# A change to a kernel

A Trainium2 kernel in raw Bass. Each change is traced through the code before it is run; then its result is given, and at the end why.

## The inputs

From the reference program:

~~~python
kernel_name = 'mk_recurrent_d1_jaxref_r8_8d5eb6'
~~~

The reference program's inputs, by name, type and shape:

~~~text
L0_attn_hidden_states: float32 [2, 1024, 512]
L0_attn_W_in: float32 [2048, 512]
L0_attn_conv_w: float32 [1024, 4]
L0_attn_conv_b: float32 [1024]
L0_attn_W_x: float32 [64, 1024]
L0_attn_W_dt: float32 [1024, 32]
L0_attn_b_dt: float32 [1024]
L0_attn_A_log: float32 [1024, 16]
L0_attn_D: float32 [1024]
L0_attn_W_out: float32 [512, 1024]
L0_ffn_gate_w: float32 [512, 8]
L0_ffn_expert_w: float32 [8, 512, 512]
~~~

## The kernel

This version passes the check below. Parts that the changes do not touch are left out, as marked.

~~~python
from contextlib import ExitStack
import concourse.bass as bass
from concourse import mybir
F32 = mybir.dt.float32
I32 = mybir.dt.int32
ALU = mybir.AluOpType
ACT = mybir.ActivationFunctionType
AX_X = mybir.AxisListType.X
P = 128
BATCH, SEQ, H = 2, 1024, 512
D_IN, N, K, R, E = 1024, 16, 4, 32, 8
TOK = BATCH * SEQ
TC = 512
NCH = TOK // TC
PER_ROW = SEQ // TC
NT = D_IN // P
HK = H // P
TT = TC // P
NG = 4
NQ = N // NG
CH = P // NG
NR = P // CH
UNITS = NR * NQ
# ... lines 24 to 26 left out
LNEXP, SILU = "natural_log_exp_and_others", "silu_and_others"
TILES = NCH * NT
QUADS = NQ * TILES
RING = 4
REP = 16 * NR
RT = SEQ // P
SLOTS = 2 * RT + E - 1
ROWS = SLOTS * P
# ... lines 35 to 40 stand in the diff
    return SLOT_STEPS.get(NT * (c % PER_ROW) + t, (None, None))
def early_x(c, t):
    return EARLY_X.get(t) if c < NCH - 1 else None
# ... lines 44 to 47 left out
def on_pool(m):
    return m % NQ in POOL_QUADS.get(m // NQ % (PER_ROW * NT), ())
def dve_pairs(m):
    return m - pool_pairs(m)
def kept_states(m):
    c, rest = divmod(m, NQ * NT)
    kept = 2 * NQ * NT * ((c + 1) // 2)
    return kept + (2 * rest if c % PER_ROW < PER_ROW - 1 else 0)
def scan_moe(nc, x, wx_in, wg_in, wdt_in, wxp, wring, gate_w, means, a_log, conv_w, conv_b, d_skip,
             token_ids, route_consts, bc_dram, rep_rows, xn_rows, xnT_rows, order, slot_rows, s_rows, out):
    with ExitStack() as ctx:
# ... lines 59 to 62 left out
        def sem(name):
            return ctx.enter_context(nc.semaphore(name))
        xnT = sb("xnT", 2, HK, TC)
        w_out = sb("w_out", NT, H)
        drive = sb("drive", RING, NR, TC)
        rep = sb("rep", 2, NR, 2, TC)
        w_ring = sb("w_ring", 2, HK, H)
        w_x = sb("w_x", HK, P)
        w_g = sb("w_g", HK, P)
        w_dt = sb("w_dt", NT, P)
        w_ssm = sb("w_ssm", NT, SSM)
        w_gate = sb("w_gate", HK, CH)
        mean_w = sb("mean_w", SSM)
        eps = sb("eps", 1)
        xy = sb("xy", 2, NT, TC)
        gate = sb("gate", TC)
        moe = sb("moe", TT, H)
        b_all, c_all = sb("b_all", NQ, TC), sb("c_all", NQ, TC)
        x_pad = sb("x_pad", TC + K - 1)
        halo = sb("halo", NT, K - 1)
        no_halo = sb("no_halo", K - 1)
        t_e, t_w, t_l = sb("t_e", TC), sb("t_w", TC), sb("t_l", TC)
        dtu = sb("dtu", 2, TC)
        dt, u = dtu[:, 0, :], dtu[:, 1, :]
        dt_in = sb("dt_in", TC)
        x_slot = sb("x_slot", H)
        xT_slot = sb("xT_slot", HK, P)
# ... lines 90 to 93 left out
        cw, cb, dsk = sb("cw", NT * K), sb("cb", NT), sb("dsk", NT)
# ... lines 95 to 100 left out
        e_row = sb("e_row", BATCH * SLOTS, dtype=I32)
        slot_tok = sb("slot_tok", BATCH * SLOTS, dtype=I32)
        spare = [moe[:, i, :] for i in range(TT)]
        ident_i, stats, mv = spare[0][:, 0:P], spare[1][:, 0:96], spare[1][:, 96:128]
        stats, mv = stats.rearrange("p (k f) -> p k f", f=6), mv.rearrange("p (k f) -> p k f", f=2)
        nv, nl, nr, nt_, m1 = (spare[1][:, 128 + 16 * k:144 + 16 * k] for k in range(5))
        logit, rank, cmp_ = (spare[2][:, 128 * k:128 * (k + 1)].rearrange("p (t e) -> p t e", e=E) for k in range(3))
        first, both, pos = (spare[0][:, 128 * k:128 * (k + 1)].rearrange("p (t e) -> p t e", e=E) for k in (1, 2, 3))
        ahead, sel = (spare[1][:, 128 * k:128 * (k + 1)].rearrange("p (t e) -> p t e", e=E) for k in (2, 3))
        count, tiles, tile0, tile1 = (spare[2][:, 384 + 16 * k:400 + 16 * k].rearrange("p (b e) -> p b e", e=E)
                                      for k in range(4))
        consts = spare[3][:, 0:2 * P + SLOTS]
        before, ones, slot_no = consts[:, 0:P], consts[:, P:2 * P], consts[:, 2 * P:2 * P + SLOTS]
        r1, r2, e1, e2, e_no = (spare[3][:, lo:lo + n] for lo, n in ((288, 16), (304, 16), (320, 16), (336, 16), (352, BATCH * SLOTS)))
        logit_T, past = res, res[:, 0:BATCH * SLOTS * E].rearrange("p (b j e) -> p b j e", j=SLOTS, e=E)
        x_in = rep[:, :, :, :, :].rearrange("p a r k t -> p (a r k) t")
        x_w = drive[:, 0:2, :, :].rearrange("p s r t -> p (s r) t")
        later_xnT = xy[:, 1, :, :].rearrange("p (c k) t -> p c k t", k=HK)
        second = [x_slot[:, :], xT_slot[:, :, :].rearrange("p k m -> p (k m)"), y_slot[:, :], res[:, :]]
# ... lines 120 to 126 stand in the diff
            return (x_ps[:, :], dt_ps[:, :], f_ps[:, :], sc[:, 0, :])[i]
        def gate_bank(c, t):
            return x_ps if t == NT - 1 and c < NCH - 1 else dt_ps
        def residual(c, i):
# ... lines 131 to 136 stand in the diff
        s_wx, s_wg = sem("s_wx"), sem("s_wg")
        s_wdt = sem("s_wdt")
        s_dtu = sem("s_dtu")
        s_wr = [sem(f"s_wr{s}") for s in range(2)]
        s_bc0 = sem("s_bc0")
        s_b = [sem(f"s_b{q}") for q in range(NQ)]
        s_c = [sem(f"s_c{q}") for q in range(NQ)]
        s_rep = [sem(f"s_rep{a}") for a in range(2)]
        s_wo = sem("s_wo")
# ... lines 146 to 154 left out
        xn_ok = sem("xn_ok")
        tr_mm, tr_ev = sem("tr_mm"), sem("tr_ev")
        lgT_mm, lgT_ok, lg_mm = sem("lgT_mm"), sem("lgT_ok"), sem("lg_mm")
        lg_d, lg_e = sem("lg_d"), sem("lg_e")
        pick_ok, pos_mm = sem("pick_ok"), sem("pos_mm")
        slot_ok, prob_ok = sem("slot_ok"), sem("prob_ok")
        tok_zero = sem("tok_zero")
        s_zero, s_xn = sem("s_zero"), sem("s_xn")
        s_scat, s_list = [sem(f"s_scat{b}") for b in range(BATCH)], sem("s_list")
# ... lines 164 to 169 left out
        x_mm, x_ev = sem("x_mm"), sem("x_ev")
        pad_ok, tap_ok, halo_ok = sem("pad_ok"), sem("tap_ok"), sem("halo_ok")
        conv_ok, x_ok = sem("conv_ok"), sem("x_ok")
# ... lines 173 to 178 left out
        decay_ok, drive_ok, scan_ok = sem("decay_ok"), sem("drive_ok"), sem("scan_ok")
# ... lines 180 to 186 left out
        x_t = x.rearrange("(n p) h -> n p h", p=P)
        out_t = out.rearrange("(n p) h -> n p h", p=P)
        w_rows = wring.rearrange("e p k m -> (e p) k m")
        block = ctx.enter_context(nc.Block())
        def column(t, q, r):
            return t * UNITS + q * NR + r
        def low_done(eng, m):
            if on_pool(m):
# ... lines 195 to 205 stand in the diff
            for dst, src in ((a_neg[:, :], a_log), (w_ssm[:, :, :], wxp), (w_gate[:, :, :], gate_w),
                             (cw[:, :], conv_w), (cb[:, :], conv_b), (dsk[:, :], d_skip),
                             (mean_w[0:SSM, :], means), (tok_ids[:, :], token_ids),
                             (consts[:, :], route_consts)):
                sp.dma_start(dst, src).then_inc(s_const, 16)
            for g in range(1, NCH):
                for i in range(TT):
                    sp.dma_start(x_in[:, g * TT + i, :], x_t[g * TT + i]).then_inc(s_x[g], 16)
# ... lines 214 to 217 left out
            def load_w_x(j):
                if j > NT:
                    sp.wait_ge(x_mm, j)
# ... lines 221 to 225 left out
            for b in range(BATCH):
                sp.dma_start(order[b].rearrange("(p j) o -> p (j o)", p=P),
                             slot_tok[:, SLOTS * b:SLOTS * (b + 1)]).then_inc(s_zero, 16)
            for k in range(16):
                sp.wait_ge(xn_ok, k + 1)
                sp.dma_start(xn_rows[P * k:P * (k + 1), :], x_in[:, k, :]).then_inc(s_xn, 16)
            for c in range(2, NCH):
                sp.wait_ge(tr_ev, TT * (c + 1))
                sp.dma_start(xnT_rows[c - 2], later_xnT[:, c - 2, :, :]).then_inc(s_stage, 16)
            def load_order(b):
                sp.wait_ge(s_scat[b], 16 * 2 * RT)
# ... lines 237 to 239 left out
            def load_expert(b, j):
# ... lines 241 to 244 left out
                row = sp.value_load(e_row[0:1, SLOTS * b + j:SLOTS * b + j + 1], min_val=0, max_val=P * (E - 1))
# ... lines 246 to 249 left out
                sp.dma_start(xnT[:, c % 2, :, :], xnT_rows[c - 2]).then_inc(s_xnT, 16)
            def spread(k):
# ... lines 252 to 258 stand in the diff
                                 rows.broadcast_to([CH, NG, 2 * TC])).then_inc(s_rep[k % 2], 16)
            def store_rows(c):
                sp.wait_ge(dtin_ok, c + 1)
                sp.dma_start(bc_dram[c], dt_in[R:R + 2 * N, :]).then_inc(s_bc0, 16)
            def spread_rows(c, q, k, dst, done):
                rows = bc_dram[c, k:k + N, :].rearrange("(o g q) t -> q o g t", o=1, q=NQ)[q]
                sp.dma_start(dst[:, q, :], rows.broadcast_to([CH, NG, TC])).then_inc(done[q], 16)
            def spread_b(c, q):
# ... lines 267 to 273 stand in the diff
                    m = NQ * (NT * c - 1) + q
                    low_done(sp, m)
# ... lines 276 to 284 left out
                sp.wait_ge(s_keep, 16 * TT * (b + 1))
                sp.dma_start(w_ring[:, 0, :, :], s_rows[b].rearrange("(i p) h -> p i h", p=P)).then_inc(s_s, 16)
# ... lines 287 to 293 stand in the diff
                    sp.wait_ge(o_add, TT * c)
                sp.dma_start(w_ring[:, 1, :, :], rows).then_inc(s_res[c], 16)
            store_rows(0)
            for q in range(NQ):
                spread_b(0, q)
            sp.wait_ge(s_xn, 16 * 16)
            sp.wait_ge(tr_mm, 16)
# ... lines 301 to 312 stand in the diff
                    load_residual(c - 1)
                if chunk_end:
                    store_rows(c + 1)
                    for q in range(NQ):
# ... lines 317 to 360 left out
        def _(pool):
# ... lines 362 to 366 left out
            def put_in_order(b, lo, hi):
                for k in range(RT * b + lo, RT * b + hi):
# ... lines 369 to 374 stand in the diff
                m = SLOTS * b + j
                if b and j == 0:
# ... lines 377 to 383 left out
            def gather_pairs(c, lo, hi):
                b = c // PER_ROW
                if lo == 0:
# ... lines 387 to 389 left out
                for i in range(lo, hi):
# ... lines 391 to 396 left out
            def drives(m):
                n, q = divmod(m, NQ)
                if n >= TILES:
                    return
# ... lines 401 to 407 stand in the diff
                pool.tensor_tensor(drive[:, m % RING, :, :], rep[:, n % 2, :, 1, :],
                                   b_all[:, q:q + 1, :].broadcast_to([P, NR, TC]), ALU.mult).then_inc(drive_ok, 1)
            def low_products(m):
                n, q = divmod(m, NQ)
# ... lines 412 to 414 left out
                pool.wait_ge(scan_ok, NR * m + 2)
# ... lines 416 to 419 left out
                pool.tensor_tensor(drive[:, m % RING, 0:2, :], drive[:, m % RING, 0:2, :],
                                   c_all[:, q:q + 1, :].broadcast_to([P, 2, TC]), ALU.mult).then_inc(pool_ok, 1)
            def add_residual(c, i):
                k = TT * c + i
# ... lines 424 to 434 stand in the diff
                b, even = c // PER_ROW, c % PER_ROW == 0
                first_slot, second_slot = slots_at(c, t)
                after_odd, after_even = c and even and t == 0, not even and t == NT - 2
                added = c - 1 if (c and even and t == 1) or (not even and t == NT - 1) else None
                drives(NQ * n + 2)
                low_products(NQ * n)
# ... lines 441 to 466 stand in the diff
                    if not even:
                        add_residual(added, 3)
# ... lines 469 to 471 left out
            for i in range(TT):
                add_residual(NCH - 1, i)
# ... lines 474 to 479 stand in the diff
                ins.then_inc(act_link, 1)
                act.wait_ge(act_link, links[0])
            def copy_transposed(tiles):
                for k in tiles:
                    act.wait_ge(tr_mm, k + 1)
                    c, j = divmod(k, TT)
                    to = xnT[:, c, :, :] if c < 2 else later_xnT[:, c - 2, :, :]
                    act.copy(to[:, :, P * j:P * (j + 1)],
# ... lines 488 to 505 stand in the diff
                act.activation(xy[:, c % 2, t, :], xy[:, c % 2, t, :], ACT.Silu).then_inc(x_ok, 1)
            act.wait_ge(ln_v, 1)
            link(act.activation(nl[:, 0:TT], nv[:, 0:TT], ACT.Ln))
            act.activation(nr[:, 0:TT], nl[:, 0:TT], ACT.Exp, scale=-0.5).then_inc(ln_r, 1)
            act.wait_ge(s_const, 16 * 9)
# ... lines 511 to 532 stand in the diff
                    act.wait_ge(dt_ok, k)
                act.activation(t_e[:, :], dt_ps[:, :], ACT.Abs).then_inc(abs_ok, 1)
                act.wait_ge(abs_ok, k + 1)
                act.activation(t_e[:, :], t_e[:, :], ACT.Exp, scale=-1.0).then_inc(exp_ok, 1)
                act.wait_ge(exp_ok, k + 1)
                act.activation(t_w[:, :], t_e[:, :], ACT.Identity, bias=1.0)
                act.activation(t_l[:, :], t_e[:, :], ACT.Ln, bias=1.0).then_inc(ln_ok, 1)
            def keep_dt(k):
# ... lines 541 to 543 left out
                act.copy(dt, dt_ps[:, :]).then_inc(dt_cp, 1)
            def keep_states(m, h):
                n, q = divmod(m, NQ)
# ... lines 547 to 549 left out
                lo = column(t, q, 2 * h)
                if h == 0 and on_pool(m):
                    last = drive[:, m % RING, 0:2, TC - 1]
                else:
                    last = sc[:, 2 * h:2 * h + 2, TC - 1]
                act.activation(state[:, lo:lo + 2], last, ACT.Copy).then_inc(state_ok, 1)
            def decays(m, h):
                n, q = divmod(m, NQ)
# ... lines 558 to 560 left out
                if m:
                    if h:
                        act.wait_ge(high_ok, m)
                    elif on_pool(m - 1):
                        act.wait_ge(scan_ok, NR * (m - 1) + 2)
# ... lines 566 to 572 left out
                for r in (2 * h, 2 * h + 1):
                    lo = column(t, q, r)
                    act.activation(sc[:, r, :], rep[:, n % 2, r, 0, :], ACT.Exp,
                                   scale=a_neg[:, lo:lo + 1]).then_inc(decay_ok, 1)
            def copy_slot_T(b, j):
# ... lines 578 to 585 left out
                act.copy(xT_slot[:, :, :], f_ps[:, :].rearrange("p (k t) -> p k t", k=HK)).then_inc(xt_ev, 1)
            def copy_slot_y(b, j):
# ... lines 588 to 595 left out
                act.copy(y_slot[:, :], f_ps[:, :]).then_inc(f_ev, 1)
# ... lines 597 to 602 left out
            def copy_out(c, i):
# ... lines 604 to 606 left out
                act.copy(moe[:, i, :], x_ps[:, :]).then_inc(s_ev, 1)
# ... lines 608 to 611 left out
            def keep_rows(k):
                act.wait_ge(dt_cp, k + 1)
                act.wait_ge(dt_ok, k + 1)
                if k >= 2:
                    rep_landed(act, k - 2)
                act.dma_start(rep_rows[k % 2], dtu[:, :, :].rearrange("p k t -> p (k t)")).then_inc(s_dtu, 16)
            def diagonal(n):
                if n:
                    act.wait_ge(skip_mm, n)
                act.activation(diag[:, :], ident[:, :], ACT.Copy, scale=dsk[:, n % NT:n % NT + 1]).then_inc(diag_ok, 1)
# ... lines 622 to 627 left out
            def scale_first(c):
                if c == 0:
                    act.wait_ge(prob_ok, 1)
                for i in range(TT):
                    act.wait_ge(s_pair[i], 16 * 2 * (c + 1))
                    act.activation(moe[:, i, :], moe[:, i, :], ACT.Copy,
                                   scale=p1[:, TT * c + i:TT * c + i + 1]).then_inc(scaled, 1)
            def silu_moe(c, lo, hi):
                act.wait_ge(comb_ok, TT * c + hi)
                act.activation(moe[:, lo:hi, :], moe[:, lo:hi, :], ACT.Silu).then_inc(moe_ok, hi - lo)
# ... lines 638 to 642 left out
            def rms_root(c):
                act.wait_ge(mean_mm, c + 1)
# ... lines 645 to 655 stand in the diff
                c, t = divmod(n, NT)
                m = NQ * n
# ... lines 658 to 672 left out
                if t < NT - 1:
                    keep_rows(n + 1)
# ... lines 675 to 678 left out
                if early is not None:
                    copy_x(NT * (c + 1) + early)
# ... lines 681 to 684 left out
                if chunk_end:
                    keep_rows(n + 1)
                decays(m + 2, 0)
                act.preload_act_table_set(SILU)
                if left is not None:
                    silu_x(NT * (c + 1) + left)
# ... lines 691 to 718 left out
            act.preload_act_table_set(SILU)
# ... lines 720 to 722 left out
        def _(dve):
# ... lines 724 to 728 left out
            def newton(v, r, t):
                link(dve.tensor_tensor(t, v, r, ALU.mult))
                link(dve.tensor_tensor(t, t, r, ALU.mult))
                link(dve.tensor_scalar(t, t, -0.5, 1.5, ALU.mult, ALU.add))
                link(dve.tensor_tensor(r, r, t, ALU.mult))
# ... lines 734 to 737 left out
            def variances(chunks):
                for g in chunks:
                    dve.wait_ge(s_x[g], 16 * TT)
                    for k in range(g * TT, (g + 1) * TT):
                        dve.bn_stats(stats[:, k, :], x_in[:, k, :]).then_inc(dve_link, 1)
                        links[0] += 1
                dve.wait_ge(dve_link, links[0])
                lo, hi = chunks[0] * TT, (chunks[-1] + 1) * TT
                for k in range(lo, hi):
                    dve.bn_aggr(mv[:, k, :], stats[:, k, :]).then_inc(dve_link, 1)
# ... lines 748 to 768 stand in the diff
                    dve.wait_ge(lg_mm, 1)
                    link(dve.tensor_copy(logit[:, :, :].rearrange(per_chunk, j=TT),
                                         sc[:, 3, :].rearrange("p (j c f) -> p c j f", c=NCH, f=CH)[:, :, :, 0:E]))
                    link(dve.tensor_reduce(m1, logit[:, :, :], AX_X, ALU.max))
                    link(dve.memset(rank[:, :, :], 0.0))
                for e in range(lo, hi):
                    if e:
                        dve.tensor_tensor(cmp_[:, :, 0:e], logit[:, :, e:e + 1].broadcast_to([P, 16, e]),
                                          logit[:, :, 0:e], ALU.is_gt).then_inc(dve_link, 1)
                        links[0] += 1
                    dve.tensor_tensor(cmp_[:, :, e:E], logit[:, :, e:e + 1].broadcast_to([P, 16, E - e]),
                                      logit[:, :, e:E], ALU.is_ge).then_inc(dve_link, 1)
                    links[0] += 1
                    dve.wait_ge(dve_link, links[0])
                    link(dve.tensor_tensor(rank[:, :, :], rank[:, :, :], cmp_[:, :, :], ALU.add))
                if hi < E:
                    return
                link(dve.tensor_tensor(logit[:, :, :], logit[:, :, :],
                                       m1.rearrange("p (t o) -> p t o", o=1).broadcast_to([P, 16, E]),
                                       ALU.subtract))
                dve.sem_inc(lg_d, 1)
                link(dve.tensor_scalar(first[:, :, :], rank[:, :, :], 1.0, None, ALU.is_le))
                link(dve.tensor_scalar(both[:, :, :], rank[:, :, :], 2.0, None, ALU.is_le))
                dve.sem_inc(pick_ok, 1)
            def route_rows():
                dve.wait_ge(pos_mm, 1)
                earlier = y_ps[:, 0:128].rearrange("p (t e) -> p t e", e=E)
                in_tile = y_ps[:, 128:256].rearrange("p (b j e) -> p b j e", j=RT, e=E)
                ah = ahead[:, :, :].rearrange(per_row, j=RT)
                link(dve.memset(ahead[:, :, :], 0.0))
                for j in range(1, RT):
                    link(dve.tensor_tensor(ah[:, :, j, :], ah[:, :, j - 1, :], in_tile[:, :, j - 1, :], ALU.add))
                link(dve.tensor_tensor(count[:, :, :], ah[:, :, RT - 1, :], in_tile[:, :, RT - 1, :], ALU.add))
                link(dve.tensor_scalar(tiles[:, :, :], count[:, :, :], 0.0, None, ALU.is_gt))
                for j in range(1, RT):
                    link(dve.scalar_tensor_tensor(out=tiles[:, :, :], in0=count[:, :, :], scalar=float(P * j),
                                                  in1=tiles[:, :, :], op0=ALU.is_gt, op1=ALU.add))
                link(dve.memset(tile0[:, :, :], 0.0))
                for e in range(1, E):
                    link(dve.tensor_tensor(tile0[:, :, e], tile0[:, :, e - 1], tiles[:, :, e - 1], ALU.add))
                link(dve.tensor_tensor(tile1[:, :, :], tile0[:, :, :], tiles[:, :, :], ALU.add))
                link(dve.tensor_tensor(pos[:, :, :], ahead[:, :, :], earlier, ALU.add))
                for b in range(BATCH):
                    link(dve.scalar_tensor_tensor(out=pos[:, RT * b:RT * (b + 1), :],
                                                  in0=tile0[:, b:b + 1, :].broadcast_to([P, RT, E]), scalar=float(P),
                                                  in1=pos[:, RT * b:RT * (b + 1), :], op0=ALU.mult, op1=ALU.add))
                link(dve.tensor_tensor(both[:, :, :], both[:, :, :], first[:, :, :], ALU.subtract))
                for pick, r, row in ((first, r1, row1), (both, r2, row2)):
                    link(dve.tensor_tensor(sel[:, :, :], pick[:, :, :], pos[:, :, :], ALU.mult))
                    link(dve.tensor_reduce(r, sel[:, :, :], AX_X, ALU.add))
                    link(dve.tensor_copy(row[:, :], r))
                for b in range(BATCH):
                    link(dve.tensor_tensor(past[:, b, :, :], tile1[:, b:b + 1, :].broadcast_to([P, SLOTS, E]),
                                           slot_no.rearrange("p (j o) -> p j o", o=1).broadcast_to([P, SLOTS, E]),
                                           ALU.is_le))
                link(dve.tensor_reduce(e_no, past.rearrange("p b j e -> p (b j) e"), AX_X, ALU.add))
                link(dve.tensor_scalar(e_no, e_no, float(E - 1), float(P), ALU.min, ALU.mult))
                link(dve.tensor_copy(e_row[:, :], e_no))
                dve.sem_inc(slot_ok, 1)
            def route_weights():
                dve.wait_ge(lg_e, 1)
                for pick, e_sum in ((first, e1), (both, e2)):
                    link(dve.tensor_tensor(sel[:, :, :], pick[:, :, :], logit[:, :, :], ALU.mult))
# ... lines 832 to 834 left out
                link(dve.tensor_tensor(p1[:, :], e1, r1, ALU.mult))
                dve.tensor_tensor(p2[:, :], e2, r1, ALU.mult).then_inc(prob_ok, 1)
            def convolve(j):
                c, t = divmod(j, NT)
                dve.wait_ge(tap_ok, j + 1)
                if c == 1:
                    dve.wait_ge(s_stage, 16 * (NCH - 2))
                    dve.wait_ge(lgT_mm, 1)
# ... lines 843 to 849 stand in the diff
                        link(tap)
# ... lines 851 to 864 stand in the diff
                link(dve.scalar_tensor_tensor(out=dt_ps[:, :], in0=dt_ps[:, :], scalar=0.0, in1=t_e[:, :],
                                              op0=ALU.max, op1=ALU.add))
                link(dve.scalar_tensor_tensor(out=dt_ps[:, :], in0=t_w[:, :], scalar=-1.0, in1=dt_ps[:, :],
                                              op0=ALU.add, op1=ALU.subtract))
                dve.tensor_tensor(dt_ps[:, :], t_l[:, :], dt_ps[:, :], ALU.subtract).then_inc(sp_ok, 1)
# ... lines 870 to 873 left out
                dve.tensor_tensor(u, dt_ps[:, :], xy[:, c % 2, t, :], ALU.mult).then_inc(dt_ok, 1)
            def scans(m, h):
# ... lines 876 to 882 stand in the diff
                for r in (2 * h, 2 * h + 1):
                    lo = column(t, q, r)
                    to = drive[:, m % RING, r, :] if h == 0 and on_pool(m) else sc[:, r, :]
                    dve.wait_ge(decay_ok, NR * m + r + 1)
                    dve.tensor_tensor_scan(to, sc[:, r, :], drive[:, m % RING, r, :],
                                           state[:, lo:lo + 1] if follows else 0.0,
                                           ALU.mult, ALU.add).then_inc(scan_ok, 1)
            def products(m, h):
                n, q = divmod(m, NQ)
                c, t = divmod(n, NT)
                dve.wait_ge(scan_ok, NR * m + 2 * h + 2)
                if t == 0:
                    dve.wait_ge(s_c[q], 16 * (c + 1))
                dve.tensor_tensor(drive[:, m % RING, 2 * h:2 * h + 2, :], sc[:, 2 * h:2 * h + 2, :],
                                  c_all[:, q:q + 1, :].broadcast_to([P, 2, TC]),
                                  ALU.mult).then_inc(high_ok if h else low_ok, 1)
# ... lines 899 to 905 left out
            def gate_tile(n):
                c, t = divmod(n, NT)
                dve.wait_ge(sum_ok, NQ * (n + 1))
                dve.wait_ge(g_ok, n + 1)
                dve.tensor_tensor(xy[:, c % 2, t, :], y_ps[:, :], gate[:, :], ALU.mult).then_inc(gated, 1)
            def combine(c):
                for i in range(TT):
                    k = TT * c + i
                    dve.wait_ge(scaled, k + 1)
                    dve.scalar_tensor_tensor(out=moe[:, i, :], in0=second[i], scalar=p2[:, k:k + 1], in1=moe[:, i, :],
                                             op0=ALU.mult, op1=ALU.add).then_inc(comb_ok, 1)
            def out_tile(c, i):
# ... lines 918 to 923 left out
                dve.tensor_tensor(moe[:, i, :], s_part, moe[:, i, :], ALU.mult).then_inc(o_mul, 1)
            def rms(c):
                dve.wait_ge(ssm_r, c + 1)
                r, mean, tmp = t_w[0:SSM, :], x_ps[0:SSM, :], t_l[0:SSM, :]
                link(dve.scalar_tensor_tensor(out=mean, in0=mean, scalar=RMS_EPS, in1=r, op0=ALU.add, op1=ALU.mult))
                link(dve.tensor_tensor(mean, mean, r, ALU.mult))
                link(dve.scalar_tensor_tensor(out=tmp, in0=mean, scalar=-3.0, in1=r, op0=ALU.add, op1=ALU.mult))
                if c:
                    dve.wait_ge(s_bc0, 16 * c)
# ... lines 933 to 941 stand in the diff
                early, late = early_x(c, t), late_x(c, t)
                chunk_end = t == NT - 1 and c < NCH - 1
# ... lines 944 to 955 left out
                if early is not None:
                    convolve(NT * (c + 1) + early)
# ... lines 958 to 964 left out
                if late is not None:
                    convolve(NT * (c + 1) + late)
# ... lines 967 to 989 left out
        def _(pe):
            pe.wait_ge(id_ok, 1)
            def transposes(tiles):
                for k in tiles:
                    pe.wait_ge(xn_ok, k + 1)
                    if k >= 2:
                        pe.wait_ge(tr_ev, k - 1)
                    for h in range(HK):
                        last = pe.transpose(sc[:, k % 2, P * h:P * (h + 1)], x_in[:, k, P * h:P * (h + 1)],
                                            ident[:, :])
                    last.then_inc(tr_mm, 1)
            def router_logits():
                for h in range(HK):
                    for c in range(NCH):
                        last = pe.matmul(f_ps[CH * c:CH * (c + 1), :], w_gate[:, h, :],
                                         xn_part(c, h), start=(h == 0), stop=(h == HK - 1))
                last.then_inc(lgT_mm, 1)
            def turn_logits():
                pe.wait_ge(lgT_ok, 1)
                for j in range(TT):
                    last = pe.transpose(sc[:, 3, P * j:P * (j + 1)], logit_T[:, P * j:P * (j + 1)], ident[:, :])
                last.then_inc(lg_mm, 1)
            def count_pairs():
                pe.wait_ge(pick_ok, 1)
                for k, m in enumerate((before, ones)):
                    last = pe.matmul(y_ps[:, P * k:P * (k + 1)], m, both[:, :, :].rearrange("p t e -> p (t e)"),
                                     start=True, stop=True)
                last.then_inc(pos_mm, 1)
            def project_x(j, w):
                c, t = divmod(j, NT)
                for h in range(HK):
                    last = pe.matmul(x_bank(j), w(h), xnT[:, c % 2, h, :],
                                     start=(h == 0), stop=(h == HK - 1))
                last.then_inc(x_mm, 1)
            def next_x(j):
                c, t = divmod(j, NT)
                pe.wait_ge(s_wx, 16 * (j - NT + 1))
                pe.wait_ge(conv_ok, j)
# ... lines 1028 to 1036 left out
            def add_ssm(c, t):
                pe.wait_ge(x_ok, NT * c + t + 1)
                mm = pe.matmul(dt_ps[0:SSM, :], w_ssm[:, t, :], xy[:, c % 2, t, :], start=(t == 0), stop=(t == NT - 1))
                if t == NT - 1:
                    mm.then_inc(ssm_mm, 1)
            def means_of(c):
                pe.wait_ge(sq_ok, c + 1)
                pe.wait_ge(x_ok, NT * (c + 1))
                pe.matmul(x_ps[0:SSM, :], mean_w[0:SSM, :], t_e[0:SSM, :], start=True, stop=True).then_inc(mean_mm, 1)
# ... lines 1046 to 1093 left out
            def skip(n):
# ... lines 1095 to 1098 left out
                pe.matmul(y_ps[:, :], diag[:, :], xy[:, c % 2, t, :], start=True, stop=False).then_inc(skip_mm, 1)
            def sums(m):
                low_done(pe, m)
                pe.wait_ge(high_ok, m + 1)
                for r in range(NR):
                    last = pe.matmul(y_ps[CH * r:CH * (r + 1), :], stack[:, :], drive[:, m % RING, r, :],
                                     start=False, stop=(m % NQ == NQ - 1))
                last.then_inc(sum_ok, 1)
            def out_tile(c, i, lo=0, hi=NT):
                k, b = TT * c + i, c // PER_ROW
                if k == 0:
                    pe.wait_ge(s_wo, 16 * 2)
                pe.wait_ge(gated, NT * c + hi)
# ... lines 1112 to 1123 left out
                elif lo == 0:
# ... lines 1125 to 1130 left out
                    else:
                        low_done(pe, QUADS - 1)
                bank = x_ps[:, :] if c % PER_ROW == 0 else out_bank(c, i)
                for t in range(lo, hi):
                    last = pe.matmul(bank, xy[:, c % 2, t, P * i:P * (i + 1)], w_out[:, t, :],
                                     start=(t == 0), stop=(t == NT - 1))
                if hi == NT:
                    last.then_inc(o_mm, 1)
            transposes(range(TT))
            pe.wait_ge(s_const, 16 * 9)
# ... lines 1141 to 1165 stand in the diff
                m = NQ * n
                b, even = c // PER_ROW, c % PER_ROW == 0
# ... lines 1168 to 1188 left out
                if rms_tile:
                    pe.wait_ge(g_ok, n + 1)
                    for s in range(NT):
                        add_ssm(c + 1, s)
# ... lines 1193 to 1218 left out
def kernel(**inputs):
# ... lines 1220 to 1231 left out
    for lo, count in ((0, R), (R, N), (R + N, N)):
# ... lines 1233 to 1239 left out
    w_out = v["W_out"].T.reshape(2, HK, P, H).transpose(0, 2, 1, 3)
# ... lines 1241 to 1271 left out
~~~

## The check

Each version is built for the chip and then run in the instruction-level simulator with its race detector on. The run must end, and the outputs must be finite and agree with the reference within bounds. A version can fail by a data race, a semaphore race, a deadlock, NaN or inf, wrong values, a read of memory that it has not written, or a refusal by the build. The simulator fills memory that was never written with NaN and refuses most reads of bytes that still belong to an earlier tile. The race detector takes semaphore waits and drains, with what follows from them, as order. Queue order serves between TensorE's matmuls and transposes, except in the row-tile case below; on another engine it does not order a compute instruction's write after an earlier compute instruction's read, whatever the distance. It also counts as data races, when nothing orders them, two engines on one PSUM bank and 32-partition quadrant, reads included; two matmuls from different row tiles of one tiling mode into one bank and quadrant; and two Pool instructions in which different Q7 cores both read or both write the same 16 partitions, the cores being counted from each operand's start partition. A wait on an engine's compute instruction covers its earlier compute instructions. Most reads of SBUF or PSUM bytes last written under another tensor's name are refused, padding included.

## Change 1, to the kernel above

~~~diff
--- before.py
+++ after.py
@@ -35,6 +35,7 @@
 POOL_QUADS = {k: (0, 1, 2) if 1 < k < 14 else () for k in range(16)}
 SLOT_STEPS = {2: (None, 0), 3: (1, 2), 4: (3, 4), 5: (5, 6), 6: (7, 8), 7: (9, 10),
               8: (11, 12), 9: (13, 14), 10: (15, 16), 11: (17, 18), 12: (19, 20), 13: (21, 22)}
+TURNS = {2: range(4, 6), 3: range(6, 8), 4: range(8, 10), 5: range(10, 12), 6: range(12, 14), 7: range(14, 16)}
 EARLY_X = {3: 1, 4: 3, 5: 5, 6: 7}
 LATE_X = {2: 0, 3: 2, 4: 4, 5: 6}
 def slots_at(c, t):
@@ -120,7 +121,11 @@
         sc = ps("sc_ps", NR, TC)
         y_ps, x_ps, dt_ps, f_ps = ps("y_ps", TC), ps("x_ps", TC), ps("dt_ps", TC), ps("f_ps", TC)
         def x_bank(j):
-            return sc[:, 2, :] if j < NT and j % 2 else x_ps[:, :]
+            return (x_ps[:, :], sc[:, 2, :], sc[:, 3, :])[j % 3] if j < NT else x_ps[:, :]
+        def padded(j):
+            if j >= NT or j % 3 == 0:
+                return x_pad[:, :]
+            return drive[:, 1 + j % 3, 0:2, :].rearrange("p r t -> p (r t)")[:, 0:TC + K - 1]
         def out_bank(c, i):
             if c < NCH - 1:
                 return x_ps[:, :] if i % 2 == 0 else f_ps[:, :]
@@ -131,6 +136,7 @@
             return w_ring[:, 1, i, :] if c < NCH - 1 else b_all[:, i, :]
         def xn_part(c, h):
             return xnT[:, c, h, :] if c < 2 else later_xnT[:, c - 2, h, :]
+        first_ok = sem("first_ok")
         s_const = sem("s_const")
         s_x = [sem(f"s_x{g}") for g in range(NCH)]
         s_xw = sem("s_xw")
@@ -195,11 +201,15 @@
                 eng.wait_ge(pool_ok, pool_pairs(m + 1))
             else:
                 eng.wait_ge(low_ok, dve_pairs(m + 1))
+        def drives_done(eng, count):
+            eng.wait_ge(first_ok, 1)
+            if count > 1:
+                eng.wait_ge(drive_ok, count - 1)
         def rep_landed(eng, k):
             eng.wait_ge(s_rep[k % 2], REP * (k // 2 + 1))
         @block.sync
         def _(sp):
-            for i in range(TT):
+            for i in range(TT // 2):
                 sp.dma_start(x_in[:, i, :], x_t[i]).then_inc(s_x[0], 16)
             sp.dma_start(x_w[:, :, :].rearrange("p t (k m) -> p t k m", k=HK),
                          wx_in.rearrange("t p k m -> p t k m")).then_inc(s_xw, 16)
@@ -252,7 +262,7 @@
                 sp.wait_ge(s_dtu, 16 * (k + 1))
                 if k >= 2:
                     sp.wait_ge(decay_ok, UNITS * (k - 1))
-                    sp.wait_ge(drive_ok, NQ * (k - 1))
+                    drives_done(sp, NQ * (k - 1))
                 for r in range(NR):
                     rows = rep_rows[k % 2, CH * r:CH * (r + 1), :].rearrange("c (o f) -> c o f", o=1)
                     sp.dma_start(rep[:, k % 2, r, :, :].rearrange("p k t -> p (k t)"),
@@ -267,7 +277,7 @@
                 if q == 0:
                     sp.wait_ge(s_bc0, 16 * (c + 1))
                 if c:
-                    sp.wait_ge(drive_ok, NQ * (NT * c - 1) + q + 1)
+                    drives_done(sp, NQ * (NT * c - 1) + q + 1)
                 spread_rows(c, q, 0, b_all, s_b)
             def spread_c(c, q):
                 if c:
@@ -287,7 +297,7 @@
             def load_residual(c):
                 rows = x[TC * c:TC * (c + 1), :].rearrange("(i p) h -> p i h", p=P)
                 if c == NCH - 1:
-                    sp.wait_ge(drive_ok, QUADS)
+                    drives_done(sp, QUADS)
                     sp.dma_start(b_all[:, :, :], rows).then_inc(s_res[c], 16)
                     return
                 if c % PER_ROW:
@@ -301,12 +311,13 @@
             spread(0)
             for q in range(NQ):
                 spread_c(0, q)
-            for half in range(2):
-                sp.dma_start(w_out[:, HK * half:HK * (half + 1), :], wring[E + half]).then_inc(s_wo, 16)
             for n in range(TILES):
                 c, t = divmod(n, NT)
                 b, even = c // PER_ROW, c % PER_ROW == 0
                 first_slot, second_slot = slots_at(c, t)
+                if n == 3:
+                    for half in range(2):
+                        sp.dma_start(w_out[:, HK * half:HK * (half + 1), :], wring[E + half]).then_inc(s_wo, 16)
                 chunk_end = t == NT - 1 and c < NCH - 1
                 if not even and t == NT - 2:
                     load_kept(c - 1)
@@ -369,6 +380,12 @@
                     for row in (row1, row2):
                         pool.indirect_dma_start(order[b][:, :], bass.IndirectOffsetOnAxis(ap=row[:, k:k + 1], axis=0),
                                                 tok_ids[:, k:k + 1], None).then_inc(s_scat[b], 16)
+            def puts_at(n, q):
+                if n < 2:
+                    return 0, NQ * n + q, NQ * n + q + 1
+                if n < 6 and q in (0, 2):
+                    return 1, 2 * (n - 2) + q // 2, 2 * (n - 2) + q // 2 + 1
+                return 0, 0, 0
             def gather_slot(b, j):
                 if j is None:
                     return
@@ -401,7 +418,7 @@
                 c, t = divmod(n, NT)
                 if m >= RING:
                     pool.wait_ge(sum_ok, m - RING + 1)
-                if q == 0:
+                if q == 0 or m == 1:
                     rep_landed(pool, n)
                 if t == 0:
                     pool.wait_ge(s_b[q], 16 * (c + 1))
@@ -424,11 +441,7 @@
                 pool.wait_ge(o_mul, k + 1)
                 pool.wait_ge(s_res[c], 16)
                 pool.tensor_tensor(moe[:, i, :], moe[:, i, :], residual(c, i), ALU.add).then_inc(o_add, 1)
-            pool.wait_ge(slot_ok, 1)
-            pool.wait_ge(s_const, 16 * 9)
-            pool.wait_ge(s_zero, 16 * BATCH)
-            pool.wait_ge(x_mm, NT)
-            drives(0)
+            pool.wait_ge(conv_ok, NT)
             drives(1)
             for n in range(TILES):
                 c, t = divmod(n, NT)
@@ -441,26 +454,26 @@
                 if after_odd or after_even:
                     gather_pairs(c - 1, 0, 2)
                 if n == 0:
-                    put_in_order(0, 0, 4)
-                if 1 <= n <= 4:
-                    put_in_order(1, 2 * n - 2, 2 * n - 1)
+                    pool.wait_ge(slot_ok, 1)
+                    pool.wait_ge(s_const, 16 * 9)
+                    pool.wait_ge(s_zero, 16 * BATCH)
+                put_in_order(*puts_at(n, 0))
                 gather_slot(b, second_slot)
                 drives(NQ * n + 3)
                 low_products(NQ * n + 1)
                 if after_odd or after_even:
                     gather_pairs(c - 1, 2, TT)
-                if n == 0:
-                    put_in_order(0, 4, RT)
-                if 1 <= n <= 4:
-                    put_in_order(1, 2 * n - 1, 2 * n)
+                put_in_order(*puts_at(n, 1))
                 drives(NQ * n + 4)
                 low_products(NQ * n + 2)
+                put_in_order(*puts_at(n, 2))
                 if added is not None:
                     add_residual(added, 0)
                 if c and even and t == 2:
                     add_residual(c - 1, 3)
                 drives(NQ * n + 5)
                 low_products(NQ * n + 3)
+                put_in_order(*puts_at(n, 3))
                 if added is not None:
                     add_residual(added, 1)
                     add_residual(added, 2)
@@ -474,6 +487,8 @@
         @block.scalar
         def _(act):
             links = [0]
+            for i in range(TT // 2, TT):
+                act.dma_start(x_in[:, i, :], x_t[i]).then_inc(s_x[0], 16)
             act.preload_act_table_set(LNEXP)
             def link(ins):
                 links[0] += 1
@@ -488,18 +503,19 @@
                              sc[:, k % 2, :].rearrange("p (k t) -> p k t", k=HK)).then_inc(tr_ev, 1)
             def copy_x(j):
                 c, t = divmod(j, NT)
-                if j:
-                    act.wait_ge(conv_ok, j)
-                    act.wait_ge(halo_ok, j)
+                kept = j - 2 if j < NT else j
+                if kept > 0:
+                    act.wait_ge(conv_ok, kept)
+                    act.wait_ge(halo_ok, kept)
                 pad = halo[:, t, :] if c % PER_ROW else no_halo[:, :]
-                act.activation(x_pad[:, 0:K - 1], pad, ACT.Copy).then_inc(pad_ok, 1)
+                act.activation(padded(j)[:, 0:K - 1], pad, ACT.Copy).then_inc(pad_ok, 1)
                 act.wait_ge(x_mm, j + 1)
-                act.copy(x_pad[:, K - 1:], x_bank(j)).then_inc(x_ev, 1)
+                act.copy(padded(j)[:, K - 1:], x_bank(j)).then_inc(x_ev, 1)
                 act.wait_ge(pad_ok, j + 1)
                 act.wait_ge(x_ev, j + 1)
-                act.activation(x_bank(j), x_pad[:, 0:TC], ACT.Identity, scale=cw[:, t * K:t * K + 1],
+                act.activation(x_bank(j), padded(j)[:, 0:TC], ACT.Identity, scale=cw[:, t * K:t * K + 1],
                                bias=cb[:, t:t + 1]).then_inc(tap_ok, 1)
-                act.activation(halo[:, t, :], x_pad[:, TC:TC + K - 1], ACT.Copy).then_inc(halo_ok, 1)
+                act.activation(halo[:, t, :], padded(j)[:, TC:TC + K - 1], ACT.Copy).then_inc(halo_ok, 1)
             def silu_x(j):
                 c, t = divmod(j, NT)
                 act.wait_ge(conv_ok, j + 1)
@@ -511,22 +527,19 @@
             act.activation(a_neg[:, :], a_neg[:, :], ACT.Exp).then_inc(a_exp, 1)
             copy_transposed(range(TT))
             copy_x(0)
+            copy_x(1)
             act.wait_ge(ln_v, 2)
             link(act.activation(nl[:, TT:], nv[:, TT:], ACT.Ln))
             act.activation(nr[:, TT:], nl[:, TT:], ACT.Exp, scale=-0.5).then_inc(ln_r, 1)
             act.preload_act_table_set(SILU)
-            copy_transposed(range(TT, NCH * TT))
             silu_x(0)
-            copy_x(1)
-            silu_x(1)
+            for t in range(2, NT):
+                copy_x(t)
+                copy_transposed(TURNS[t])
+                silu_x(t - 1)
             act.wait_ge(lgT_mm, 1)
             act.copy(logit_T[:, :], f_ps[:, :]).then_inc(lgT_ok, 1)
-            for t in range(2, NT):
-                copy_x(t)
-                silu_x(t)
-            act.preload_act_table_set(LNEXP)
-            act.wait_ge(lg_d, 1)
-            act.activation(logit[:, :, :], logit[:, :, :], ACT.Exp).then_inc(lg_e, 1)
+            silu_x(NT - 1)
             def softplus(k):
                 act.wait_ge(dt_mm, k + 1)
                 if k:
@@ -645,11 +658,14 @@
                 link(act.activation(t_w[0:SSM, :], x_ps[0:SSM, :], ACT.Ln, bias=eps[0:SSM, 0:1]))
                 act.activation(t_w[0:SSM, :], t_w[0:SSM, :], ACT.Exp, scale=-0.5).then_inc(ssm_r, 1)
             rms(0)
+            act.preload_act_table_set(LNEXP)
             rms_root(0)
             softplus(0)
             keep_dt(0)
+            keep_rows(0)
+            act.wait_ge(lg_d, 1)
+            act.activation(logit[:, :, :], logit[:, :, :], ACT.Exp).then_inc(lg_e, 1)
             softplus(1)
-            keep_rows(0)
             act.wait_ge(a_ok, 1)
             decays(0, 0)
             for n in range(TILES):
@@ -748,21 +764,22 @@
                     links[0] += 1
                 dve.wait_ge(dve_link, links[0])
                 dve.tensor_scalar(nv[:, lo:hi], mv[:, lo:hi, 1], LN_EPS, None, ALU.add).then_inc(ln_v, 1)
-            def normalise(count, lo, hi):
+            def normalise(tiles):
+                for k in tiles:
+                    dve.tensor_scalar(x_in[:, k, :], x_in[:, k, :], mv[:, k, 0:1], nr[:, k:k + 1],
+                                      ALU.subtract, ALU.mult).then_inc(xn_ok, 1)
+            def roots(count, lo, hi):
                 dve.wait_ge(ln_r, count)
                 newton(nv[:, lo:hi], nr[:, lo:hi], nt_[:, lo:hi])
-                for k in range(lo, hi):
-                    dve.tensor_scalar(x_in[:, k, :], x_in[:, k, :], mv[:, k, 0:1], nr[:, k:k + 1],
-                                      ALU.subtract, ALU.mult).then_inc(xn_ok, 1)
             variances([0])
-            normalise(1, 0, TT)
+            roots(1, 0, TT)
+            normalise(range(TT))
             dve.wait_ge(id_ok, 1)
             link(dve.tensor_reduce(stack[:, :], ident[:, :].rearrange("p (c g) -> p c g", g=NG), AX_X, ALU.add))
             dve.sem_inc(stack_ok, 1)
             dve.wait_ge(a_exp, 1)
             dve.tensor_scalar(a_neg[:, :], a_neg[:, :], -1.0, None, ALU.mult).then_inc(a_ok, 1)
             variances(list(range(1, NCH)))
-            normalise(2, TT, NCH * TT)
             per_chunk, per_row = "p (c j) e -> p c j e", "p (b j) e -> p b j e"
             def route_ranks(lo, hi):
                 if lo == 0:
@@ -843,7 +860,7 @@
                 if c >= 2:
                     dve.wait_ge(o_mm, TT * (c - 1))
                 for k in range(1, K):
-                    tap = dve.scalar_tensor_tensor(out=x_bank(j) if k < K - 1 else xy[:, c % 2, t, :], in0=x_pad[:, k:k + TC],
+                    tap = dve.scalar_tensor_tensor(out=x_bank(j) if k < K - 1 else xy[:, c % 2, t, :], in0=padded(j)[:, k:k + TC],
                                                    scalar=cw[:, t * K + k:t * K + k + 1], in1=x_bank(j),
                                                    op0=ALU.mult, op1=ALU.add)
                     if k < K - 1:
@@ -851,14 +868,14 @@
                     else:
                         tap.then_inc(conv_ok, 1)
             dve.wait_ge(dve_link, links[0])
-            for j in range(3):
-                convolve(j)
-            route_ranks(0, E // 2)
-            convolve(3)
-            route_ranks(E // 2, E)
-            for j in range(4, NT):
-                convolve(j)
-            route_rows()
+            convolve(0)
+            roots(2, TT, NCH * TT)
+            normalise(TURNS[2])
+            convolve(1)
+            for t in range(2, NT):
+                if t + 1 in TURNS:
+                    normalise(TURNS[t + 1])
+                convolve(t)
             def step_sizes(k):
                 c, t = divmod(k, NT)
                 dve.wait_ge(ln_ok, k + 1)
@@ -876,7 +893,7 @@
                 n, q = divmod(m, NQ)
                 c, t = divmod(n, NT)
                 if h == 0:
-                    dve.wait_ge(drive_ok, m + 1)
+                    drives_done(dve, m + 1)
                 follows = c % PER_ROW > 0
                 if follows:
                     dve.wait_ge(state_ok, kept_states(m - NQ * NT) + h + 1)
@@ -933,9 +950,17 @@
                     dve.wait_ge(dt_mm, NT * c)
                 dve.scalar_tensor_tensor(out=dt_in[0:SSM, :], in0=tmp, scalar=-0.5, in1=dt_ps[0:SSM, :],
                                          op0=ALU.mult, op1=ALU.mult).then_inc(dtin_ok, 1)
+            route_ranks(0, E // 2)
             rms(0)
+            route_ranks(E // 2, E)
             step_sizes(0)
+            route_rows()
             route_weights()
+            rep_landed(dve, 0)
+            dve.wait_ge(s_b[0], 16)
+            dve.wait_ge(conv_ok, NT)
+            dve.tensor_tensor(drive[:, 0, :, :], rep[:, 0, :, 1, :],
+                              b_all[:, 0:1, :].broadcast_to([P, NR, TC]), ALU.mult).then_inc(first_ok, 1)
             for n in range(TILES):
                 c, t = divmod(n, NT)
                 m = NQ * n
@@ -1141,25 +1166,22 @@
             pe.wait_ge(s_xw, 16)
             pe.wait_ge(tr_ev, TT)
             for t in range(NT):
-                if t == 1:
-                    project_x(t, lambda h: x_w[:, t, P * h:P * (h + 1)])
-                    transposes(range(TT, NCH * TT))
-                    pe.wait_ge(tr_ev, NCH * TT)
-                    add_ssm(0, 0)
-                    router_logits()
-                    continue
+                if t >= 3:
+                    pe.wait_ge(conv_ok, t - 2)
+                project_x(t, lambda h: x_w[:, t, P * h:P * (h + 1)])
                 if t >= 2:
-                    pe.wait_ge(conv_ok, t - 1)
-                project_x(t, lambda h: x_w[:, t, P * h:P * (h + 1)])
-                if t:
-                    add_ssm(0, t - 1)
-                if t == 2:
-                    turn_logits()
-            count_pairs()
+                    transposes(TURNS[t])
+                    add_ssm(0, t - 2)
+            add_ssm(0, NT - 2)
+            pe.wait_ge(tr_ev, NCH * TT)
+            router_logits()
             add_ssm(0, NT - 1)
+            turn_logits()
             means_of(0)
             step_sizes(0)
+            count_pairs()
             step_sizes(1)
+            pe.wait_ge(slot_ok, 1)
             pe.wait_ge(stack_ok, 1)
             for n in range(TILES):
                 c, t = divmod(n, NT)
~~~

### Trace

1. Hunks in order.
 - TURNS: tiles 4..15 in pairs for t = 2..7.
 - `x_bank`: three PSUM banks for j < 8 (x_ps, sc 2, sc 3). `padded`: x_pad, or drive slot 2 or 3.
 - `first_ok`, `drives_done`: split the old drive_ok count.
 - SP: two x tiles instead of four; drive waits in `spread`, `spread_b` and `load_residual` reworded; w_out load moved to n == 3.
 - Pool: `puts_at`, rep wait at m == 1, start waits changed, drives(0) dropped, scatters spread over tiles.
 - ACT: two x DMAs; `copy_x` two tiles ahead; transposes interleaved; LNEXP preload and logits Exp moved later.
 - DVE: `normalise`/`roots` split, routing moved around rms(0), drive 0 computed on DVE.
 - PE: startup loop rewritten; count_pairs between the step_sizes calls; slot_ok wait added.

2. Space for `padded`. drive[:, s, 0:2, :] flattens to 1024 columns and 515 are taken. j%3 = 1 gives slot 2, 2 gives slot 3. `x_w` is drive[:, 0:2], 4096 columns, so the pads never touch the weights. Columns 0:3 and 3:515 are written before they are read, under the name drive.

3. Reuse of a pad. For j = 3, `kept` = 1: conv_ok ≥ 1 and halo_ok ≥ 1, so tile 0's taps and halo copy are over. j = 7 waits for 5, so tile 4, the previous user of slot 2, is done. j = 8 takes the full wait of 8. Closed.

4. PSUM banks. PE at t = 3 waits conv_ok ≥ 1 before rewriting x_ps; at t = 7 conv_ok ≥ 5, tile 4 having used sc 2. ACT's tap on tile j+1 and DVE's taps on tile j use different banks. Transposes stay in sc 0 and 1, and `tr_ev, k - 1` covers the old content. turn_logits writes sc 3, the bank of tiles 2 and 5; it follows add_ssm(0, 7), which waits x_ok ≥ 8, hence after every convolve. decays on sc 2 and 3 come after ACT's `lg_d` wait, and DVE increments lg_d after its copy out of sc 3.

5. Does the startup cycle block?
 - PE projects tiles 0, 1, 2 with no conv wait, then transposes 4 and 5, which need xn_ok 6.
 - ACT does copy_x(0) and copy_x(1), then ln_v 2. DVE raises ln_v in variances, before convolve(0). ACT gives ln_r 2 and silu_x(0) waits conv_ok 1; DVE runs convolve(0) from tap_ok 1. Then roots, normalise 4 and 5, convolve(1).
 - ACT t = 2: copy_x(2) needs x_mm 3, already issued; tr_mm 6; silu_x(1) needs conv_ok 2. Each is available.
 - t = 7: DVE normalised 14 and 15 at its t = 6, before convolve(6); PE needs conv_ok 5 and add_ssm(0, 5) needs x_ok 6. ACT's silu_x(6) needs conv_ok 7, which needs tap 7 only. All advance.
 - Tail: add_ssm(0, 6) needs x_ok 7, from ACT's t = 7. router_logits gives lgT_mm; ACT copies, then silu_x(7); PE's last add_ssm passes, and turn_logits has lgT_ok.

6. Routing order. DVE waits lg_mm, then ssm_r in rms(0). ACT's rms(0) and rms_root(0) ask nothing of the routing in the printed part. PE step_sizes(0) follows dtin_ok; softplus(0) and DVE step_sizes(0) pair through ln_ok. count_pairs needs pick_ok, raised before DVE's step_sizes(0). route_rows then gets pos_mm. lg_d is raised before ACT's wait needs it, and lg_e before route_weights. PE's slot_ok wait keeps skip(0) off y_ps while DVE reads the counts.

7. Activation sets. The moved preload puts LNEXP before rms_root(0), which uses Ln and Exp. Only the hidden body of rms(0) now runs under SILU. The Trainium skill says cheap functions are in every set; the body is left out. The logits Exp runs with LNEXP active.

8. Question: does Pool's drives(2) or drives(3) overwrite a pad that ACT's halo copy still reads? conv_ok ≥ 8 alone does not cover halo of tile 7, since that copy follows tap_ok. However drives(1) now calls `rep_landed(pool, n)` at m == 1. s_rep[0] comes from spread(0), which waits s_dtu, issued in keep_rows(0) after `dt_cp, k + 1`; dt_cp is incremented by a later ACT instruction and so covers halo of tile 7. That read is ordered.

9. DVE's drive 0. It waits s_rep[0] = 64, s_b[0] = 16 and conv_ok 8. PE's reads of x_w in slot 0 precede x_mm, tap and conv. The SBUF fp32 operands are legal on VectorE. Readers go through first_ok: scans m = 0 use first_ok alone, m = 1 adds drive_ok ≥ 1, which is m = 1's own increment. spread(2) needs first_ok and drive_ok ≥ 3, exactly quads 0..3. load_residual needs QUADS - 1. The counts agree.

10. DRAM and x DMAs. s_x[0] gets 2 + 2 increments of 16, and DVE waits for 64, the full total. spread(0) overwrites rep only after s_xn 256 and tr_mm 16; tiles 4..15 are all normalised by then. w_out's wait `s_wo, 16 * 2` stays in PE's first out_tile.

11. Scatters. Batch 0: n = 0, 1 and q = 0..3 give rows 0..7. Batch 1: n = 2..5 and q = 0, 2 give 0..7. Each total is 16 DMAs, as load_order's 256 demands. slot_ok, s_const and s_zero are waited before the first put.

12. Does the later end of the scatters block SP? Batch 0's last put follows drives(9), and drives(8) needs rep 2 from spread(2). A load_order(0) ahead of spread(2) in SP's stream would form a cycle. The place of load_order in SP's loop is left out. The first gather comes at n = 2, so the list is needed only there; the printed lines show no cycle. Batch 1 ends at n = 5 and its gathers start at chunk 2.

13. Weighing. No race, bank conflict or count error stands in the printed lines. The riskiest new access is Pool's write over pads in drive slots 2 and 3; `if q == 0 or m == 1: rep_landed(pool, n)` closes it through dt_cp. The remaining risk is a deadlock at the unseen load_order call. The forecast is a pass.

Verdict before the run: it passes the check (chance of passing: 72 in 100).

### Result

The version passed the check.

## Why change 1 passed

A near version failed with a data race:

~~~text
RaceCondition: Single-core race (core 0)
WRITE(rep) without proper synchronization with prior op READ(rep) which is Pool instruction #10, but this WRITE is only synchronized with Pool instructions through #8. The current op is SDMA packets on HWDGE queue of SP (qSPDynamicHW) engines 0,1,2,3,4,5,6,7,8,9,10,11,12,13,14,15 (#52 on engine 0).
Prior Instruction I-1331 :  PL TensorTensor wait:S[s_b2]>=16 out=[dt.float32@drive_set+4096:[[8192, 128], [1, 2048]]] in=[dt.float32@rep_set+512:[[8192, 128], [1024, 4], [1, 512]], dt.float32@b_all_set+1024:[[2048, 128], [0, 4], [1, 512]]] op=AluOpType.mult  update:S[drive_ok]++1
[cut]
~~~

From that version to this one:

~~~diff
--- before.py
+++ after.py
@@ -419,5 +419,5 @@
                 if m >= RING:
                     pool.wait_ge(sum_ok, m - RING + 1)
-                if q == 0:
+                if q == 0 or m == 1:
                     rep_landed(pool, n)
                 if t == 0:
~~~

Pool's first reads of `rep` could most easily have broken. Previously `drives(0)` met `if q == 0` and waited for `rep_landed(pool, 0)`, which covered quads 1 to 3 behind it in the same stream. The change moves quad 0 to DVE, with its own `rep_landed(dve, 0)`, so Pool begins with `drives(1)`. Its q is 1, and the next q of 0 comes only at m = 4. `if q == 0 or m == 1` restores the wait: s_rep[0] at 64, all four DMAs of `spread(0)`.

The near version has only `if q == 0`. Its message names a Pool read with output at drive_set+4096 (slot 2), b_all_set+1024 (q = 2) and rep_set+512: this is `drives(2)`, waiting only on `S[s_b2]>=16` there. The writer is likely a DMA of `spread(0)`, since `spread(2)` waits for drive_ok 3, which covers that read; the message does not name the call. `conv_ok` 8 and the b rows do not order Pool after `spread(0)`, so Pool could read the slot before it was filled.

The deciding rule comes from the code and the message: a consumer must be ordered after the DMA's completion, as Pool is here by its wait for the full count. The Trainium skill agrees that only the full completion count means the data has landed.

On a chip. No chip run of this version is shown, and a pass in the simulator leaves that open.

The trace in hindsight. The forecast was right. Step 8 decided it by finding `rep_landed(pool, n)` at m == 1. It credited the line only with protecting the pads in drive slots 2 and 3 from an early overwrite, which is also true: tile 7 uses slot 2, and s_rep[0] is reached only after a later ACT instruction's dt_cp. It did not ask what orders Pool's own read of `rep` after `spread(0)`, the fault in the near run, so the reason is partial. Step 7 left the hidden ACT body of rms(0) open, and step 12 left the place of load_order open; the pass settles the second for the simulator.

To carry over. When the first call of a series moves to another engine, check which waits only that call made, and that the old engine's remaining calls still wait for the full DMA count before their first read.
